# A change to a kernel

A Trainium2 kernel in raw Bass. Each change is traced through the code before it is run; then its result is given, and at the end why.

## The inputs

From the reference program:

~~~python
kernel_name = 'mk_vit_tower_d2_tok_img256_r4_cf2a62'
~~~

The reference program's inputs, by name, type and shape:

~~~text
x: float32 [4, 64, 64, 64]
L0_tok_qkv_w: float32 [192, 64]
L0_tok_qkv_b: float32 [192]
L0_tok_proj_w: float32 [64, 64]
L0_tok_proj_b: float32 [64]
L0_attn_W_qkv: float32 [192, 64]
L0_attn_W_proj: float32 [64, 64]
L0_attn_b_proj: float32 [64]
L0_attn_temperature: float32 [1]
L0_ffn_route_id: int32 [64]
L0_ffn_Wi: float32 [128, 64]
L0_ffn_bi: float32 [128]
L0_ffn_Wr: float32 [2, 16, 128, 128]
L0_ffn_br: float32 [2, 16, 128]
L0_ffn_Ws: float32 [2, 1, 128, 128]
L0_ffn_bs: float32 [2, 1, 128]
L0_ffn_Wo: float32 [64, 128]
L0_ffn_bo: float32 [64]
L1_attn_Wqkv: float32 [64, 192]
L1_attn_bqkv: float32 [192]
L1_ffn_weight: float32 [1, 8, 64, 64]
L1_ffn_proj_w: float32 [8, 64]
L1_ffn_proj_b: float32 [8]
L1_ffn_scale: float32 [1, 1, 64]
~~~

## The kernel

This version passes the check below. Parts that the changes do not touch are left out, as marked.

~~~python
from contextlib import ExitStack
import numpy as np
import concourse.bass as bass
from concourse import mybir
F32 = mybir.dt.float32
BF16 = mybir.dt.bfloat16
I32 = mybir.dt.int32
ALU = mybir.AluOpType
ACT = mybir.ActivationFunctionType
AX = mybir.AxisListType
P = 128
B, H, W, C = 4, 64, 64, 64
NH, HD = 8, 8
TOK = B * H * W
TILES = TOK // P
WIN = 8
QP = 4
NQ = QP * QP
HALF = 3
KS = QP + 2 * HALF
NKL = KS * KS
NKT = WIN * WIN
PW = W + 2 * HALF
CMOD = 12
NAUG = KS + CMOD + 1
BIG = 1.0e9
HID, NEXP, NLAY = 128, 16, 2
KL_ROWS = C + NAUG
NG = 8
EPS = 1e-5
ALPHA = 0.99
STRIPS = H // QP
GP = 4
def shape_tables():
# ... lines 35 to 37 left out
    d = ch % HD
    half = HD // 2
    freq = (1.0 / 10000.0 ** (np.arange(0, half, 2, dtype=np.float32) / half)).astype(np.float32)
    f = freq[(d % half) // 2]
    wpos = np.arange(WIN * W)
    pos = np.where((d < half)[:, None], (wpos // WIN % WIN)[None, :], (wpos % WIN)[None, :])
    ang = (pos.astype(np.float32) * f[:, None]).astype(np.float32)
    cos, sin = np.cos(ang), np.sin(ang) * np.where(d % 2 == 0, -1.0, 1.0)[:, None]
    scale = np.float32(HD ** -0.5)
    t["cos"] = np.concatenate([cos, cos * scale]).astype(np.float32)
    t["sin"] = np.concatenate([sin, sin * scale]).astype(np.float32)
    hq = np.arange(P)
    t["headmask"] = (hq[:, None] // NQ == ch[None, :] // HD).astype(np.float32)
    t["sel"] = (hq[:, None] % NQ == np.arange(NQ)[None, :]).astype(np.float32)
    t["onehot"] = np.repeat(np.eye(32, dtype=np.float32)[:, :, None], NKL, 2).reshape(32, -1)
    aug = np.zeros((STRIPS, NAUG, KS, PW), np.float32)
    for r in range(KS):
# ... lines 55 to 60 left out
    aug[STRIPS - 1, KS + CMOD, KS - HALF:, :] = 1
    t["kaug"] = aug.reshape(STRIPS, NAUG, KS * PW)
    qa = np.zeros((NAUG, QP, W), np.float32)
    for r in range(QP):
# ... lines 65 to 72 left out
    qa[KS + CMOD] = -BIG
    qa = qa.reshape(NAUG, QP, W // QP, QP).transpose(0, 2, 1, 3).reshape(NAUG, W // QP, 1, NQ)
    t["qaug"] = np.repeat(qa, NH, 2).reshape(NAUG, -1)
    i = np.arange(P, dtype=np.float64)
    dm = np.where(i[None, :] >= i[:, None], ALPHA ** (i[None, :] - i[:, None]), 0.0) / np.sqrt(C)
    t["decay"] = dm.astype(np.float32)
    t["decay_q"] = np.tile((ALPHA ** (i + 1) / np.sqrt(C))[None, :], (C, 2)).astype(np.float32)
    t["keep"] = np.repeat((np.arange(TOK // 256) % STRIPS != 0).astype(np.float32)[None, :], P, 0)
    t["decay_k"] = (ALPHA ** (P - 1 - i))[:, None].astype(np.float32)
    return t
def build(nc, a, out):
    ctx = ExitStack()
    with ctx:
        def sb(name, shape, dt=F32):
            return ctx.enter_context(nc.sbuf_tensor(name, shape, dt))
        def sem(name):
            return ctx.enter_context(nc.semaphore(name))
        bank = {n: ctx.enter_context(nc.psum_tensor("ps_" + n, [P, 512], F32)) for n in ("T", "J1", "AV", "OT")}
        double = [ctx.enter_context(nc.psum_tensor("ps_D%d" % n, [P, 1024], F32)) for n in range(2)]
        bank["J2"], bank["MX"] = double[0][:, 0:512], double[0][:, 512:1024]
        bank["S0"], bank["S1"] = double[1][:, 0:512], double[1][:, 512:1024]
        h = sb("h", [P, TILES, C])
        ident = sb("ident", [P, P])
        cos, sin = sb("cos", [P, 512]), sb("sin", [P, 512])
        headmask, sel = sb("headmask", [P, C]), sb("sel", [P, NQ])
        onehot_f = h[0:32, 0:32 * NKL // C, :].rearrange("p t c -> p (t c)")
        onehot = sb("onehot", [P, 32 * NKL], BF16)
        decay, decay_q, decay_k = sb("decay", [P, P]), sb("decay_q", [C, 256]), sb("decay_k", [P, 1])
        w_qk, w_qk_swap, w_v1, w_p1 = sb("w_qk", [P, 128]), sb("w_qk_swap", [P, 128]), sb("w_v1", [P, C]), sb("w_p1", [P, C])
        w_q2, w_k2, w_v2, w_p2 = sb("w_q2", [P, C]), sb("w_k2", [P, C]), sb("w_v2", [P, C]), sb("w_p2", [P, C])
        temp = sb("temp", [C, 1])
        w_i = sb("w_i", [P, HID])
        experts = sb("experts", [P, NLAY, NEXP + 1, HID + 1])
        shared = sb("shared", [P, NLAY, HID + 1])
        w_o, b_o, ones_row = sb("w_o", [P, C]), sb("b_o", [P, C]), sb("ones_row", [P, P])
        w_q3, w_k3, w_kv3 = sb("w_q3", [P, C]), sb("w_k3", [P, C]), sb("w_kv3", [P, 128])
        w_gate = sb("w_gate", [P, 3 * NG])
        w_bin, w_rest = sb("w_bin", [P, C * C * NG // P]), sb("w_rest", [P, C * C * NG // P])
        w_3 = sb("w_3", [P, 3, C * C * NG // P], BF16)
        w_parts = sb("w_parts", [P, C * C], BF16)
        pair_sel = sb("pair_sel", [P, 2], BF16)
        pair_f = sb("pair_f", [P, 2])
        scale_bc = sb("scale_bc", [P, C])
        route_i, route_f, route_ok, route_x = sb("route_i", [1, 64], I32), sb("route_f", [1, 64]), sb("route_ok", [1, 64]), sb("route_x", [1, 64], I32)
        minus_half = sb("minus_half", [P, 4])
        zeros = sb("zeros", [C, HALF * PW])
        xin = sb("xin", [P, 4, C])
        xT = sb("xT", [P, 512])
        t_cos, t_sin, rot = sb("t_cos", [P, 512]), sb("t_sin", [P, 512]), sb("rot", [P, 512])
        qexp = sb("qexp", [P, NH * 512])
        q_blocks = qexp[:, :].rearrange("k (p h q) -> k p h q", h=NH, q=NQ)
        kpatch, xpatch = sb("kpatch", [P, 2, 16 * NKL]), sb("xpatch", [P, 2, 16 * NKL])
        kst, xst = sb("kst", [P, KS * PW]), sb("xst", [C, KS * PW])
        vsb = sb("vsb", [P, 2, 16, P])
        m_sb, mT = sb("m_sb", [P, P]), sb("mT", [P, 2, P], BF16)
        prob = sb("prob", [P, 2, 512])
        rec, selr, msk = sb("rec", [P, 2, GP]), sb("selr", [P, 2, GP * NQ]), sb("msk", [P, 2, GP * C])
        aT = sb("aT", [P, 512])
        rstd_warm = sb("table_warm", [P, 1])
        xn = sb("xn", [P, 4, C])
        xpad, kpad, q_sb = sb("xpad", [P, WIN * PW]), sb("kpad", [C, WIN * PW]), sb("q_sb", [C, 512])
        xnT = [sb("xnT%d" % n, [P, 256]) for n in range(3)]
        ln_sb = {}
        for n, t in (("pre", 4), ("ffn", 2), ("ret", 2), ("bin", 2)):
            ln_sb[n] = (sb("stats_" + n, [P, t, 6]), sb("mv_" + n, [P, t, 2]), sb("veps_" + n, [P, t]), sb("rstd_" + n, [P, t]))
        xn_f, xn_r = sb("xn_f", [P, 2, C]), sb("xn_r", [P, 2, C])
        keep = sb("keep", [P, NSTRIP])
        hidT = sb("hidT", [P, 3, 256])
        w_exp = sb("w_exp", [P, NLAY, HID + 1])
        qk3, qd3 = sb("qk3", [P, 512]), sb("qd3", [P, 256])
        kd3, v3, sd3 = sb("kd3", [P, 2, C]), sb("v3", [P, 2, C]), sb("sd3", [P, 2, P])
        state = sb("state", [P, 2, C])
        xn2 = sb("xn2", [P, 2, 2, C])
        xb2 = sb("xb2", [P, 2, 256], BF16)
        g3 = sb("g3", [P, 2, 256], BF16)
        sgn, prod = sb("sgn", [P, 2, 1024], BF16), sb("prod", [P, 2, 1024], BF16)
        ys, yo = sb("ys", [P, 2, C]), sb("yo", [P, 2, C])
        kx_d = nc.dram_tensor("kx_d", (B, 2, C, PW * PW), F32, kind="Internal").ap()
        qs_d = nc.dram_tensor("qs_d", (C, TOK), F32, kind="Internal").ap()
# ... lines 152 to 157 left out
        s_parts = sem("gate_weights_split")
        s_moved = sem("gate_weight_parts_moved")
        def named(prefix, *names):
            return {n: sem(prefix + "_" + n) for n in names}
        def times(count, most=None):
            if isinstance(count, int):
                return max(min(count, most) if most else count, 0) + 1
            return count + 1
        s_settled = sem("settled")
        def settle(eng):
            eng.sem_inc(s_settled, 1)
        core = ("max_scores", "max_done", "maxT", "negmax", "scores", "exp_done", "av_done", "rec_done",
                "norm_done", "sel_done", "attn_out", "v_ps", "v_sb", "q_in", "k_in", "x_patch", "k_patch", "proj", "h_done")
        T1 = named("tok", "x_in", "xT_ps", "xT_sb", "qk_ps", "rope_mul", "rope", *core)
        T2 = named("loc", *core)
        L = named("pre", "stats", "mv", "veps", "rstd", "xn", "xT_ps", "xT_sb", "k_ps", "q_ps", "k_sb", "q_sb", "stored", "padded")
        FF = named("ffn", "stats", "mv", "veps", "rstd", "xn", "xT_ps", "xT_sb", "w_in", "hid_ps", "hid_sb", "out_ps", "h_done")
        RT = named("ret", "stats", "mv", "veps", "rstd", "xn", "xT_ps", "xT_sb", "qk_ps", "qk_sb", "kv_ps", "kd", "v", "qd", "s_ps",
                   "sd", "kv_sum", "state", "reset", "out_ps", "h_done")
        BN = named("bin", "stats", "mv", "veps", "rstd", "xn", "xT_ps", "xb", "xT_sb", "g_ps", "gates", "w_ps", "sign", "prod",
                   "y_part", "y_ps", "y_scaled", "y", "stored")
        def operand(buf, n, at, narrow):
            if narrow:
                return buf[:, at * n:(at + 1) * n].bitcast(BF16).rearrange("p (n e) -> p n e", e=2)[:, :, 1]
            return buf[:, at * n:(at + 1) * n]
        KL = C + NAUG
        q_half = [qexp[:, par * NH * 256:(par + 1) * NH * 256] for par in range(2)]
        def tok_at(p):
            return QP * (p // 2 % 2), WIN * (p // 4) + QP * (p % 2)
        def loc_at(p):
            return 0, QP * p
        TOKC = dict(nv=1, s=T1, nk=NKT, np=32, ng=8, credit=0, kv=P, at=tok_at,
                    q=lambda par, p, narrow: operand(qexp, P, p, narrow),
                    k=lambda par, p, narrow: operand(rot, NKT, p // 4, narrow), v=lambda par, p: vsb[:, par, p // 4, :])
        LOCC = dict(nv=2, s=T2, nk=NKL, np=16, ng=4, credit=4, kv=NKL, at=loc_at,
# ... lines 193 to 195 left out
        S = [bank["S0"], bank["S1"]]
        def inside(i):
            return i if not isinstance(i, int) or 0 <= i < NSTRIP else None
        def staggered(eng, strips):
            for j in range(3):
                strips(j, j % 2)
            with eng.Fori(3, NSTRIP - 1, 2) as j:
                strips(j, 1)
                strips(j + 1, 0)
            for j in range(NSTRIP - 1, NSTRIP + 3):
                strips(j, j % 2)
        def strips_ahead(eng, front, strip):
            front(0, 0)
            strip(0, 0, True)
            with eng.Fori(1, NSTRIP - 1, 2) as i:
                strip(i, 1, True)
                strip(i + 1, 0, True)
            strip(NSTRIP - 1, 1, False)
        NT = TOK // 512
        NS = TOK // 256
        block = ctx.enter_context(nc.Block())
        @block.sync
        def _(sp):
            loads = [(ident[:, :], a["ident"]), (cos[:, :], a["cos"]), (sin[:, :], a["sin"]), (headmask[:, :], a["headmask"]),
# ... lines 220 to 223 left out
                     (shared[:, :, :], a["shared"]), (w_o[:, :], a["w_o"]), (b_o[:, :], a["b_o"]),
                     (w_q3[:, :], a["w_q3"]), (w_k3[:, :], a["w_k3"]), (w_kv3[:, :], a["w_kv3"]), (w_gate[:, :], a["w_gate"]),
                     (w_bin[:, :], a["w_bin"]), (pair_f[:, :], a["pair"]), (scale_bc[:, :], a["scale"].broadcast_to((P, C))),
                     (route_i[:, :], a["route"]), (keep[:, :], a["keep"]), (experts[:, :, 0:NEXP, :], a["experts"])]
            for stage in (T1, T2, L, FF, RT, BN):
# ... lines 229 to 242 left out
            for b in range(B):
                for j in range(2):
                    for at in (0, (PW - HALF) * PW):
                        sp.dma_start(kx_d[b, j, :, at:at + HALF * PW], zeros[:, :]).then_inc(L["padded"], 16)
            with sp.Fori(0, B) as b:
                with sp.Fori(0, WIN) as w:
# ... lines 249 to 254 left out
                    sp.wait_ge(L["q_sb"], times((i + 1) * 2))
                    settle(sp)
                    sp.dma_start(dst[bass.ds(b * 2 + 1, 1), :, bass.ds((w * WIN + HALF) * PW, WIN * PW)].rearrange("a c n -> (a c) n"),
                                 xpad[0:C, :]).then_inc(L["stored"], 16)
                    sp.dma_start(dst[bass.ds(b * 2, 1), :, bass.ds((w * WIN + HALF) * PW, WIN * PW)].rearrange("a c n -> (a c) n"),
                                 kpad[:, :]).then_inc(L["stored"], 16)
                    sp.dma_start(qs_d[:, bass.ds(i * 512, 512)], q_sb[:, :]).then_inc(L["stored"], 16)
            sp.wait_ge(L["stored"], times(48 * NT))
            sp.wait_ge(L["padded"], times(16 * 4 * B))
            sp.wait_ge(T1["scores"], times(NT * TOKC["ng"]))
            for par in range(2):
                sp.dma_start(q_half[par][C:KL, :], a["qaug"]).then_inc(T2["q_in"], 16)
            def strip_in(b, s, par):
                i = b * STRIPS + s
                src = kx_d.rearrange("b j c n -> (b j) c n")
                sp.wait_ge(T2["x_patch"], times(i))
                settle(sp)
                sp.dma_start(xst[:, :], src[bass.ds(b * 2 + 1, 1), :, bass.ds(s * (QP * PW), KS * PW)].rearrange("a c n -> (a c) n")).then_inc(T2["k_in"], 16)
                sp.wait_ge(T2["k_patch"], times(i))
                settle(sp)
                sp.dma_start(kst[0:C, :], src[bass.ds(b * 2, 1), :, bass.ds(s * (QP * PW), KS * PW)].rearrange("a c n -> (a c) n")).then_inc(T2["k_in"], 16)
                sp.dma_start(kst[C:KL, :], a["kaug"][bass.ds(s, 1), :, :].rearrange("a c n -> (a c) n")).then_inc(T2["k_in"], 16)
                sp.wait_ge(T2["scores"], times(i * LOCC["ng"]))
                sp.wait_ge(T2["q_in"], times(i * 16 * NH + 32))
                for n in range(NH):
                    sp.dma_start(q_blocks[n * HD:(n + 1) * HD, 16 * par:16 * par + 16, n, :],
                                 qs_d[n * HD:(n + 1) * HD, bass.ds(i * 256, 256)].rearrange("d (p q) -> d p q", q=NQ)).then_inc(T2["q_in"], 16)
            with sp.Fori(0, B) as b:
                with sp.Fori(0, STRIPS // 2) as pair:
                    strip_in(b, pair * 2, 0)
                    strip_in(b, pair * 2 + 1, 1)
            sp.wait_ge(s_prep, 2)
            sp.wait_ge(s_route, 4)
            sp.wait_ge(s_parts, 5)
            for k in range(3):
                for g in range(NG):
                    r = P // NG
                    sp.dma_start(w_parts[k * NG + g:k * NG + g + 1, :].rearrange("a (r n) -> a r n", r=r), w_3[g * r:(g + 1) * r, k:k + 1, :]).then_inc(s_moved, 16)
            def weights_in(i):
                sp.wait_ge(FF["hid_sb"], times(i * 3))
                settle(sp)
                e = sp.value_load(route_x[0:1, bass.ds(i, 1)], min_val=0, max_val=NEXP)
                sp.dma_start(w_exp[:, :, :], experts[:, :, bass.ds(e, 1), :].rearrange("p l a n -> p l (a n)")).then_inc(FF["w_in"], 16)
            def store(i):
                sp.wait_ge(BN["y"], times(i + 1))
                settle(sp)
                sp.dma_start(o_v[:, bass.ds(i * 2, 2), :], yo[:, :, :]).then_inc(BN["stored"], 16)
            def stores(j):
                if not isinstance(j, int) or j < NS:
                    weights_in(j)
                if not isinstance(j, int) or j >= 4:
                    store(j - 4)
            for j in range(4):
                stores(j)
            with sp.Fori(4, NS) as j:
                stores(j)
            for j in range(NS, NS + 4):
                stores(j)
            sp.wait_ge(BN["stored"], times(16 * NS))
        @block.gpsimd
        def _(gp):
            fills = [(xT[:, :], 0.0), (aT[:, :], 0.0), (xnT[0][:, :], 0.0), (xnT[1][:, :], 0.0), (xnT[2][:, :], 0.0), (xT[C:C + 1, :], 1.0), (aT[C:C + 1, :], 1.0), (xnT[0][C:C + 1, :], 1.0), (xnT[1][C:C + 1, :], 1.0), (xnT[2][C:C + 1, :], 1.0),
                     (ones_row[:, :], 0.0), (ones_row[0:1, :], 1.0), (minus_half[:, :], -0.5), (zeros[:, :], 0.0), (xpad[:, :], 0.0),
                     (kpad[:, :], 0.0), (vsb[:, :, :, :], 0.0), (vsb[:, :, :, C:C + 1], 1.0), (qexp[:, :], 0.0), (onehot[:, :], 0.0),
                     (kpatch[:, :, :], 0.0), (xpatch[:, :, :], 0.0), (prob[:, :, :], 0.0), (qk3[:, :], 0.0), (qd3[:, :], 0.0), (state[:, :, :], 0.0),
                     (g3[:, :, :], 0.0), (w_parts[:, :], 0.0), (m_sb[:, :], 0.0), (experts[:, :, NEXP:NEXP + 1, :], 0.0)]
            assert len(fills) == NCONST
            for n, (dst, value) in enumerate(fills):
                if n:
                    gp.wait_ge(s_const, n)
                gp.memset(dst, value).then_inc(s_const, 1)
            gp.wait_ge(s_const, NCONST)
            def patches(buf, n):
                v = buf[0:n, :]
                return bass.AP(v.tensor, v.offset, [list(v.ap[0]), [QP, 16], [PW, KS], [1, KS]])
            def inv_std(name, q, i, after):
                _, _, veps, rstd = ln_sb[name]
                gp.wait_ge(after[0], times(*after[1:]))
                gp.wait_ge(q["veps"], times(i + 1))
                gp.tensor_tensor(rstd[:, :], veps[:, :], minus_half[:, 0:veps.shape[1]], ALU.pow).then_inc(q["rstd"], 1)
            with gp.Fori(0, NT) as i:
                inv_std("pre", L, i, (L["rstd"], i))
            def strip_patches(i, par):
                gp.wait_ge(T2["k_in"], times((i + 1) * 48))
                gp.wait_ge(T2["k_patch"], times(i))
                gp.wait_ge(T2["v_ps"], times(i * 2))
                settle(gp)
                gp.tensor_copy(xpatch[0:C, par, :].rearrange("c (p r w) -> c p r w", p=16, r=KS), patches(xst, C)).then_inc(T2["x_patch"], 1)
                gp.wait_ge(T2["scores"], times(i * LOCC["ng"]))
                settle(gp)
                gp.wait_ge(T2["x_patch"], times(i + 1))
                settle(gp)
                gp.tensor_copy(kpatch[0:KL, par, :].rearrange("c (p r w) -> c p r w", p=16, r=KS), patches(kst, KL)).then_inc(T2["k_patch"], 1)
# ... lines 348 to 350 left out
            def inv_stds(j):
                if not isinstance(j, int) or j < NS:
                    inv_std("ffn", FF, j, (BN["rstd"], j - 2))
                if not isinstance(j, int) or 1 <= j < NS + 1:
                    inv_std("ret", RT, j - 1, (FF["rstd"], j + 1, NS))
                if not isinstance(j, int) or j >= 2:
                    inv_std("bin", BN, j - 2, (RT["rstd"], j, NS))
# ... lines 358 to 364 left out
        def _(pe):
            def peak(c, i, par, g):
                q, nk, ng = c["s"], c["nk"], c["ng"]
                pe.wait_ge(q["max_done"], times(i * ng + g))
                for u in range(GP):
                    mm = pe.matmul(bank["MX"][:, u * nk:(u + 1) * nk], c["q"](par, g * GP + u, True), c["k"](par, g * GP + u, True),
                                   start=True, stop=True)
                mm.then_inc(q["max_scores"], 1)
            def turn_maxima(c, i):
                q = c["s"]
                pe.wait_ge(q["max_done"], times((i + 1) * c["ng"]))
                pe.wait_ge(q["negmax"], times(i))
                pe.transpose(bank["T"][:, 0:P], m_sb[:, :], ident[:, :]).then_inc(q["maxT"], 1)
            def attention(c, i, par, between=lambda g: None):
                q, nk, ng = c["s"], c["nk"], c["ng"]
                pe.wait_ge(q["negmax"], times(i + 1))
                def scores(g):
                    pe.wait_ge(q["exp_done"], times(i * ng + g + 1))
                    settle(pe)
                    for u in range(GP):
                        o = S[g % 2][0:nk, u * P:(u + 1) * P]
                        pe.matmul(o, c["k"](par, g * GP + u, False), c["q"](par, g * GP + u, False), start=True, stop=False)
                        mm = pe.matmul(o, onehot_v[:, g * GP + u, 0:nk], mT[:, par, :], start=False, stop=True)
                    mm.then_inc(q["scores"], 1)
                def values(g):
                    pe.wait_ge(q["exp_done"], times(i * ng + g + 3))
                    pe.wait_ge(q["norm_done"], times((i * ng + g) * 2))
                    for u in range(GP):
                        mm = pe.matmul(bank["AV"][:, u * P:(u + 1) * P], prob[0:c["kv"], g % 2, u * P:(u + 1) * P],
                                       c["v"](par, g * GP + u), start=True, stop=True)
                    mm.then_inc(q["av_done"], 1)
                def select(g):
                    pe.wait_ge(q["norm_done"], times((i * ng + g + 1) * 2))
                    if g == 0:
                        pe.wait_ge(q["attn_out"], times(i))
                        settle(pe)
                    for u in range(GP):
                        p = g * GP + u
                        r, w = c["at"](p)
                        o = bank["OT"][0:C, :].rearrange("c (r w) -> c r w", w=W)[:, r:r + QP, w:w + QP]
                        mm = pe.matmul(o, msk[:, g % 2, u * C:(u + 1) * C], selr[:, g % 2, u * NQ:(u + 1) * NQ], start=True, stop=True)
                    mm.then_inc(q["sel_done"], 1)
                for g in range(ng + 2):
                    if g < ng:
                        scores(g)
                    between(g)
                    if 1 <= g <= ng:
                        if g == 1:
                            pe.wait_ge(q["v_sb"], times((i + 1) * c["nv"]))
                        values(g - 1)
                    if g >= 2:
                        select(g - 2)
            def project(q, i, n, w):
                pe.wait_ge(q["attn_out"], times(i + 1))
                pe.wait_ge(q["h_done"], times(i))
                for t in range(n):
                    mm = pe.matmul(bank["J2"][:, t * C:(t + 1) * C], aT[:, t * P:(t + 1) * P], w[:, :], start=True, stop=True)
                mm.then_inc(q["proj"], 1)
            def turn(src, width, n, q, k):
                settle(pe)
                for t in range(n):
                    mm = pe.transpose(bank["T"][0:width, t * P:(t + 1) * P], src(t), ident[:, :])
                mm.then_inc(q[k], 1)
# ... lines 428 to 430 left out
            with pe.Fori(0, NT) as i:
# ... lines 432 to 435 left out
                pe.wait_ge(T1["h_done"], times(i))
                pe.matmul(bank["J1"][:, :], w_qk[:, :], xT[:, :], start=True, stop=True)
                pe.matmul(bank["J2"][:, :], w_qk_swap[:, :], xT[:, :], start=True, stop=True).then_inc(T1["qk_ps"], 1)
                pe.wait_ge(T1["attn_out"], times(i))
# ... lines 440 to 450 left out
            with pe.Fori(0, NT) as i:
# ... lines 452 to 457 left out
                settle(pe)
                pe.matmul(bank["J1"][0:C, :], w_k2[:, :], xw, start=True, stop=True).then_inc(L["k_ps"], 1)
                pe.matmul(bank["J2"][0:C, :], w_q2[:, :], xw, start=True, stop=True).then_inc(L["q_ps"], 1)
            pe.sem_inc(T2["scores"], LOCC["credit"])
            pe.sem_inc(T2["v_ps"], 2)
            def local_values(i, par, hf):
                pe.wait_ge(T2["x_patch"], times(i + 1))
                pe.wait_ge(T2["v_sb"], times(i * 2 + hf))
                settle(pe)
                for u in range(8):
                    p = hf * 8 + u
                    mm = pe.matmul(bank["J1"][0:NKL, u * C:(u + 1) * C], xpatch[:, par, p * NKL:(p + 1) * NKL], w_v2[:, :], start=True, stop=True)
                mm.then_inc(T2["v_ps"], 1)
            def front_part(i, par, g):
                if g in (0, 2):
                    local_values(i, par, g // 2)
                if g == 0:
                    pe.wait_ge(T2["k_patch"], times(i + 1))
                    pe.wait_ge(T2["q_in"], times((i + 1) * 16 * NH + 32))
                if g < LOCC["ng"]:
                    peak(LOCC, i, par, g)
                if g == LOCC["ng"]:
                    turn_maxima(LOCC, i)
            def front(i, par):
                for g in range(LOCC["ng"] + 1):
                    front_part(i, par, g)
            def strip(i, par, more):
                def between(g):
                    if more:
                        front_part(i + 1, 1 - par, g)
                    if g == 1 and not (isinstance(i, int) and i == 0):
                        project(T2, i - 1, 2, w_p2)
                attention(LOCC, i, par, between)
            strips_ahead(pe, front, strip)
            project(T2, NS - 1, 2, w_p2)
            pe.wait_ge(s_moved, 16 * 3 * NG + 2)
            def strips(j, par):
                f, r, g, q = (inside(j - k) for k in range(4))
                def weights(q, k, half):
                    pe.wait_ge(BN["sign"], times(q * 8 + k + 1))
                    for u in range(4):
                        mm = pe.matmul(double[k % 2][:, u * 256:(u + 1) * 256],
                                       w_parts[:, (k * 4 + u) * P:(k * 4 + u + 1) * P], g3[:, half, :], start=True, stop=True)
                    mm.then_inc(BN["w_ps"], 1)
                def reduce(k):
                    if k == 0:
                        pe.wait_ge(BN["y_scaled"], times(q))
                    pe.wait_ge(BN["prod"], times(q * 8 + k + 1))
                    for u in range(4):
                        for t in range(2):
                            mm = pe.matmul(bank["AV"][:, t * C + (k * 4 + u) * 2:t * C + (k * 4 + u) * 2 + 2],
                                           prod[:, k % 2, u * 256 + t * P:u * 256 + (t + 1) * P], pair_sel[:, :], start=True, stop=True)
                    mm.then_inc(BN["y_part"], 1)
                for k in range(8):
                    if k < 7 and q is not None:
                        weights(q, k + 1, 1 - par)
                    if k == 7 and g is not None:
                        pe.wait_ge(BN["gates"], times(g + 1))
                        weights(g, 0, par)
                    if k and q is not None:
                        reduce(k - 1)
                    if k == 0 and f is not None:
                        pe.wait_ge(FF["xn"], times((f + 1) * 2))
                        pe.wait_ge(RT["state"], times((f - 1) * 2, 2 * NS))
                        turn(lambda t: xn_f[:, t, :], C, 2, FF, "xT_ps")
                    if k == 1:
                        if f is not None:
                            pe.wait_ge(FF["xT_sb"], times(f + 1))
                            pe.wait_ge(FF["h_done"], times(f))
                            pe.matmul(bank["J1"][:, 0:256], w_i[:, :], xnT[0][:, :], start=True, stop=True).then_inc(FF["hid_ps"], 1)
                        if r is not None:
                            pe.wait_ge(RT["xn"], times((r + 1) * 2))
                            pe.wait_ge(FF["xT_sb"], times(r + 2, NS))
                            turn(lambda t: xn_r[:, t, :], C, 2, RT, "xT_ps")
                    if k == 2:
                        if f is not None:
                            pe.wait_ge(FF["w_in"], times((f + 1) * 16))
                            pe.wait_ge(FF["hid_sb"], times(f * 3 + 1))
                            pe.matmul(bank["J1"][:, 0:256], w_exp[:, 0, 0:HID], hidT[:, 0, :], start=True, stop=True).then_inc(FF["hid_ps"], 1)
                        if g is not None:
                            pe.wait_ge(BN["xn"], times((g + 1) * 2))
                            pe.wait_ge(RT["xT_sb"], times(g + 2, NS))
                            turn(lambda t: xn2[:, t, :, :], P, 2, BN, "xT_ps")
                        if r is not None:
                            pe.wait_ge(RT["xT_sb"], times(r + 1))
                            pe.wait_ge(RT["h_done"], times(r))
                            settle(pe)
                            pe.matmul(bank["OT"][0:C, 0:256], w_q3[:, :], xnT[1][:, :], start=True, stop=True)
                            pe.matmul(bank["OT"][0:C, 256:512], w_k3[:, :], xnT[1][:, :], start=True, stop=True).then_inc(RT["qk_ps"], 1)
                    if k == 3:
                        if g is not None:
                            pe.wait_ge(BN["xT_sb"], times(g + 1))
                            pe.wait_ge(FF["hid_sb"], times(g * 3 + 8, 3 * NS))
                            settle(pe)
                            pe.matmul(bank["J1"][0:3 * NG, 0:256], w_gate[:, :], xnT[2][:, :], start=True, stop=True).then_inc(BN["g_ps"], 1)
                        if r is not None:
                            pe.wait_ge(BN["xb"], times(r))
                            pe.wait_ge(BN["xT_sb"], times(r))
                            for t in range(2):
                                mm = pe.matmul(bank["T"][:, t * P:(t + 1) * P], xnT[1][:, t * P:(t + 1) * P], w_kv3[:, :], start=True, stop=True)
                            mm.then_inc(RT["kv_ps"], 1)
                        if f is not None:
                            pe.wait_ge(FF["hid_sb"], times(f * 3 + 2))
                            pe.wait_ge(BN["gates"], times(f - 1))
                            pe.matmul(bank["J1"][:, 0:256], w_exp[:, 1, 0:HID], hidT[:, 1, :], start=True, stop=True).then_inc(FF["hid_ps"], 1)
                    if k == 4:
                        if r is not None:
                            pe.wait_ge(RT["qk_sb"], times(r + 1))
                            for t in range(2):
                                mm = pe.matmul(bank["OT"][:, t * P:(t + 1) * P], qk3[:, 256 + t * P:256 + (t + 1) * P], qk3[:, t * P:(t + 1) * P],
                                               start=True, stop=True)
                            mm.then_inc(RT["s_ps"], 1)
                        if f is not None:
                            pe.wait_ge(FF["hid_sb"], times(f * 3 + 3))
                            for t in range(2):
                                pe.matmul(bank["J1"][:, t * C:(t + 1) * C], hidT[:, 2, t * P:(t + 1) * P], w_o[:, :], start=True, stop=False)
                                mm = pe.matmul(bank["J1"][:, t * C:(t + 1) * C], ones_row[:, :], b_o[:, :], start=False, stop=True)
                            mm.then_inc(FF["out_ps"], 1)
                    if k == 6 and r is not None:
                        pe.wait_ge(RT["kd"], times(r + 1))
                        pe.wait_ge(RT["v"], times(r + 1))
                        pe.wait_ge(RT["sd"], times(r + 1))
                        pe.wait_ge(RT["qd"], times(r + 1))
                        pe.wait_ge(RT["reset"], times(r + 1))
                        for t in range(2):
                            if t:
                                pe.wait_ge(RT["state"], times(r * 2 + 1))
                                settle(pe)
                            pe.matmul(bank["T"][0:C, 0:C], kd3[:, t, :], v3[:, t, :], start=True, stop=True).then_inc(RT["kv_sum"], 1)
# ... lines 587 to 593 left out
        def _(act):
            def neg_max(c, i, par):
                q = c["s"]
                act.wait_ge(q["maxT"], times(i + 1))
                act.wait_ge(q["scores"], times(i * c["ng"]))
                act.activation(mT[:, par, :], bank["T"][:, 0:P], ACT.Copy, scale=-1.0).then_inc(q["negmax"], 1)
            def attention(c, i, between=lambda g: None):
                q, nk, ng = c["s"], c["nk"], c["ng"]
                for g in range(ng):
                    act.wait_ge(q["scores"], times(i * ng + g + 1 + c["credit"]))
                    act.wait_ge(q["av_done"], times(i * ng + g + 1))
                    act.activation(prob[0:nk, g % 2, :], S[g % 2][0:nk, :], ACT.Exp).then_inc(q["exp_done"], 1)
                    between(g)
                act.wait_ge(q["sel_done"], times((i + 1) * ng + 2))
                act.wait_ge(q["proj"], times(i))
                n = c["np"] * NQ
                act.activation(aT[0:C, 0:n], bank["OT"][0:C, 0:n], ACT.Copy).then_inc(q["attn_out"], 1)
# ... lines 611 to 626 left out
            with act.Fori(0, NT) as i:
# ... lines 628 to 632 left out
                act.activation(kpad[:, :].rearrange("c (r w) -> c r w", w=PW)[:, :, HALF:HALF + W],
                               bank["J1"][0:C, :].rearrange("c (r w) -> c r w", w=W), ACT.Copy).then_inc(L["k_sb"], 1)
            def local_values(i, par, hf):
                act.wait_ge(T2["v_ps"], times(i * 2 + hf + 1 + 2))
                act.wait_ge(T2["av_done"], times((i - 1) * LOCC["ng"] + 2))
                act.activation(vsb[0:NKL, par, hf * 8:hf * 8 + 8, 0:C], bank["J1"][0:NKL, :].rearrange("p (n c) -> p n c", c=C), ACT.Copy).then_inc(T2["v_sb"], 1)
            def front(i, par):
                for hf in range(2):
                    local_values(i, par, hf)
                neg_max(LOCC, i, par)
            def strip(i, par, more):
                def between(g):
                    if more and g in (0, 2):
                        local_values(i + 1, 1 - par, g // 2)
                    if more and g == LOCC["ng"] - 1:
                        neg_max(LOCC, i + 1, 1 - par)
                attention(LOCC, i, between)
            strips_ahead(act, front, strip)
            def strips(j, par):
                f, r, g, q = (inside(j - k) for k in range(4))
                for k in range(8):
                    if q is not None:
                        act.wait_ge(BN["w_ps"], times(q * 8 + k + 1))
                        act.wait_ge(BN["prod"], times(q * 8 + k - 1))
                        act.activation(sgn[:, k % 2, :], double[k % 2][:, :], ACT.Sign).then_inc(BN["sign"], 1)
                    if k == 1:
                        if f is not None:
                            act.wait_ge(FF["xT_ps"], times(f + 1))
                            act.activation(xnT[0][0:C, :], bank["T"][0:C, 0:256], ACT.Copy).then_inc(FF["xT_sb"], 1)
                    if k == 2:
                        if f is not None:
                            act.wait_ge(FF["hid_ps"], times(f * 3 + 1))
                            act.wait_ge(FF["out_ps"], times(f))
                            act.activation(hidT[:, 0, :], bank["J1"][:, 0:256], ACT.Relu).then_inc(FF["hid_sb"], 1)
                        if r is not None:
                            act.wait_ge(RT["xT_ps"], times(r + 1))
                            act.activation(xnT[1][0:C, :], bank["T"][0:C, 0:256], ACT.Copy).then_inc(RT["xT_sb"], 1)
                    if k == 3:
                        if f is not None:
                            act.wait_ge(FF["hid_ps"], times(f * 3 + 2))
                            act.activation(hidT[:, 1, :], bank["J1"][:, 0:256], ACT.Relu, bias=w_exp[:, 0, HID:HID + 1]).then_inc(FF["hid_sb"], 1)
                        if g is not None:
                            act.wait_ge(BN["xT_ps"], times(g + 1))
                            act.wait_ge(BN["prod"], times((g - 1) * 8))
                            act.activation(xnT[2][0:C, :], bank["T"][0:C, 0:256], ACT.Copy).then_inc(BN["xT_sb"], 1)
                            act.activation(xb2[:, par, :], bank["T"][:, 0:256], ACT.Sign).then_inc(BN["xb"], 1)
                        if r is not None:
                            act.wait_ge(RT["qk_ps"], times(r + 1))
                            act.activation(qk3[0:C, :], bank["OT"][0:C, :], ACT.Copy).then_inc(RT["qk_sb"], 1)
                    if k == 4:
                        if f is not None:
                            act.wait_ge(FF["hid_ps"], times(f * 3 + 3))
                            act.activation(hidT[:, 2, :], bank["J1"][:, 0:256], ACT.Relu, bias=w_exp[:, 1, HID:HID + 1]).then_inc(FF["hid_sb"], 1)
                        if r is not None:
                            act.wait_ge(RT["kv_ps"], times(r + 1))
                            act.wait_ge(RT["kd"], times(r + 1))
                            act.activation(v3[:, :, :], bank["T"][:, 0:256].rearrange("p (t n) -> p t n", t=2)[:, :, C:2 * C], ACT.Copy).then_inc(RT["v"], 1)
            staggered(act, strips)
        @block.vector
        def _(dve):
            def maxima(c, i, g):
                q, nk, ng = c["s"], c["nk"], c["ng"]
                dve.wait_ge(q["maxT"], times(i))
                dve.wait_ge(q["max_scores"], times(i * ng + g + 1))
                dve.tensor_reduce(m_sb[:, g * GP:(g + 1) * GP], bank["MX"][:, 0:GP * nk].rearrange("p (u n) -> p u n", u=GP),
                                  AX.X, ALU.max).then_inc(q["max_done"], 1)
# ... lines 699 to 710 left out
            def moments(name, q, i, src):
                stats, mv, veps, _ = ln_sb[name]
                n = stats.shape[1]
                for t in range(n):
                    dve.bn_stats(stats[:, t, :], src(t)).then_inc(q["stats"], 1)
                for t in range(n):
                    dve.wait_ge(q["stats"], times(i * n + t + 1))
                    settle(dve)
                    dve.bn_aggr(mv[:, t, :], stats[:, t, :]).then_inc(q["mv"], 1)
                dve.wait_ge(q["mv"], times((i + 1) * n))
                dve.tensor_scalar(veps[:, :], mv[:, :, 1], EPS, None, ALU.add).then_inc(q["veps"], 1)
            def normalize(name, q, i, src, dst):
                _, mv, _, rstd = ln_sb[name]
                dve.wait_ge(q["rstd"], times(i + 1))
                dve.wait_ge(q["xT_ps"], times(i))
                for t in range(mv.shape[1]):
                    s = src(t)
                    d = dst(t)
                    if len(d.shape) == 3:
                        s = s.rearrange("p (a c) -> p a c", a=1).broadcast_to((P, 2, C))
                    dve.tensor_scalar(d, s, mv[:, t, 0:1], rstd[:, t:t + 1], ALU.subtract, ALU.mult).then_inc(q["xn"], 1)
            def rows(t0, n):
                return h[:, bass.ds(t0, n), :]
            def row(t0):
                return lambda t: h[:, bass.ds(t0 + t, 1), :].rearrange("p a c -> p (a c)")
# ... lines 736 to 755 left out
            dve.tensor_scalar(route_x[:, :], route_f[:, :], float(NEXP), None, ALU.add).then_inc(s_route, 1)
            dve.tensor_copy(w_3[:, 0, :], w_bin[:, :]).then_inc(s_parts, 1)
            dve.wait_ge(s_parts, 3)
            dve.tensor_tensor(w_rest[:, :], w_bin[:, :], w_3[:, 0, :], ALU.subtract).then_inc(s_moved, 1)
            dve.wait_ge(s_moved, 1)
            dve.tensor_copy(w_3[:, 1, :], w_rest[:, :]).then_inc(s_parts, 1)
            dve.wait_ge(s_parts, 4)
            dve.tensor_tensor(w_3[:, 2, :], w_rest[:, :], w_3[:, 1, :], ALU.subtract).then_inc(s_parts, 1)
            dve.tensor_copy(pair_sel[:, :], pair_f[:, :]).then_inc(s_moved, 1)
            with dve.Fori(0, NT) as i:
                dve.wait_ge(T1["qk_ps"], times(i + 1))
                dve.wait_ge(T1["q_in"], times(i * 16 * NH))
                dve.tensor_tensor(t_cos[:, :], bank["J1"][:, :], cos[:, :], ALU.mult).then_inc(T1["rope_mul"], 1)
                dve.tensor_tensor(t_sin[:, :], bank["J2"][:, :], sin[:, :], ALU.mult).then_inc(T1["rope_mul"], 1)
                dve.wait_ge(T1["rope_mul"], times((i + 1) * 2))
                dve.wait_ge(T1["scores"], times(i * TOKC["ng"]))
                dve.tensor_tensor(rot[0:C, :], t_cos[0:C, :], t_sin[0:C, :], ALU.add).then_inc(T1["rope"], 1)
                for pc in range(2):
                    def half(b):
                        return b[C:2 * C, :].rearrange("k (n r p c) -> k p n r c", n=16, r=QP, p=2)[:, pc, :, :, :]
                    dve.tensor_tensor(rot[C:2 * C, :].rearrange("k (n p r c) -> k p n r c", n=16, r=QP, p=2)[:, pc, :, :, :],
                                      half(t_cos), half(t_sin), ALU.add).then_inc(T1["rope"], 1)
                for g in range(TOKC["ng"]):
                    maxima(TOKC, i, g)
# ... lines 780 to 793 left out
            def front(i, par):
                for g in range(LOCC["ng"]):
                    maxima(LOCC, i, g)
            def residual(i):
                dve.wait_ge(T2["proj"], times(i + 1))
                dve.tensor_tensor(rows(i * 2, 2), bank["J2"][:, 0:128].rearrange("p (t c) -> p t c", t=2), rows(i * 2, 2), ALU.add).then_inc(T2["h_done"], 1)
            def strip(i, par, more):
                for g in range(LOCC["ng"] + 1):
                    if g < LOCC["ng"] and more:
                        maxima(LOCC, i + 1, g)
                    if g == 1 and not (isinstance(i, int) and i == 0):
                        residual(i - 1)
                    if g:
                        weigh(LOCC, i, g - 1)
# ... lines 808 to 810 left out
            def add_rows(i, ps, q):
                dve.tensor_tensor(rows(i * 2, 2), bank[ps][:, 0:128].rearrange("p (t c) -> p t c", t=2), rows(i * 2, 2), ALU.add).then_inc(q["h_done"], 1)
            def strips(j, par):
                f, r, g, q = (inside(j - k) for k in range(4))
                if f is not None:
                    moments("ffn", FF, f, row(f * 2))
                for k in range(8):
                    if q is not None:
                        dve.wait_ge(BN["sign"], times(q * 8 + k + 3))
                        dve.wait_ge(BN["y_part"], times(q * 8 + k - 1))
                        dve.tensor_tensor(prod[:, k % 2, :].rearrange("p (u n) -> p u n", u=4), sgn[:, k % 2, :].rearrange("p (u n) -> p u n", u=4),
                                          xb2[:, 1 - par:2 - par, :].broadcast_to((P, 4, 256)), ALU.mult).then_inc(BN["prod"], 1)
                    if k == 0:
                        if f is not None:
                            normalize("ffn", FF, f, row(f * 2), lambda t: xn_f[:, t, :])
                        if r is not None:
                            dve.wait_ge(FF["h_done"], times(r + 1))
                            settle(dve)
                            moments("ret", RT, r, row(r * 2))
                    if k == 1:
                        if r is not None:
                            normalize("ret", RT, r, row(r * 2), lambda t: xn_r[:, t, :])
                            dve.wait_ge(RT["state"], times(r * 2))
                            dve.tensor_scalar(state[0:C, 0, :], state[0:C, 0, :], keep[0:C, bass.ds(r, 1)], None, ALU.mult).then_inc(RT["reset"], 1)
                        if g is not None:
                            dve.wait_ge(RT["h_done"], times(g + 1))
                            settle(dve)
                            moments("bin", BN, g, row(g * 2))
                    if k == 2 and g is not None:
                        normalize("bin", BN, g, row(g * 2), lambda t: xn2[:, t, :, :])
                    if k == 3:
                        if g is not None:
                            dve.wait_ge(BN["g_ps"], times(g + 1))
                            dve.wait_ge(BN["w_ps"], times((g - 1) * 8))
                            dve.tensor_scalar(g3[0:3 * NG, par, :], bank["J1"][0:3 * NG, 0:256], 0.0, None, ALU.is_gt).then_inc(BN["gates"], 1)
                    if k == 4:
                        if r is not None:
                            dve.wait_ge(RT["kv_ps"], times(r + 1))
                            dve.wait_ge(RT["out_ps"], times(r))
                            dve.tensor_scalar(kd3[:, :, :], bank["T"][:, 0:256].rearrange("p (t n) -> p t n", t=2)[:, :, 0:C],
                                              decay_k[:, :], None, ALU.mult).then_inc(RT["kd"], 1)
                            dve.wait_ge(RT["qk_sb"], times(r + 1))
                            dve.tensor_tensor(qd3[0:C, :], qk3[0:C, 0:256], decay_q[:, :], ALU.mult).then_inc(RT["qd"], 1)
                    if k == 5:
                        if r is not None:
                            dve.wait_ge(RT["s_ps"], times(r + 1))
                            dve.tensor_tensor(sd3[:, :, :], bank["OT"][:, 0:256].rearrange("p (t n) -> p t n", t=2),
                                              decay[:, :].rearrange("p (a n) -> p a n", a=1).broadcast_to((P, 2, P)), ALU.mult).then_inc(RT["sd"], 1)
                        if f is not None:
                            dve.wait_ge(FF["out_ps"], times(f + 1))
                            add_rows(f, "J1", FF)
                    if k == 6 and r is not None:
                        for t in range(2):
                            dve.wait_ge(RT["kv_sum"], times(r * 2 + t + 1))
                            dve.wait_ge(RT["reset"], times(r + 1))
                            if t == 1:
                                dve.wait_ge(RT["state"], times(r * 2 + 1))
                                dve.wait_ge(RT["out_ps"], times(r + 1))
                            dve.scalar_tensor_tensor(out=state[0:C, 1 - t, :], in0=state[0:C, t, :], scalar=float(ALPHA ** P),
                                                     in1=bank["T"][0:C, 0:C], op0=ALU.mult, op1=ALU.add).then_inc(RT["state"], 1)
                        add_rows(r, "OT", RT)
                if q is not None:
                    dve.wait_ge(BN["y_part"], times((q + 1) * 8))
                    dve.wait_ge(BN["y"], times(q))
                    dve.tensor_tensor(ys[:, :, :], bank["AV"][:, 0:128].rearrange("p (t c) -> p t c", t=2),
                                      scale_bc[:, :].rearrange("p (a n) -> p a n", a=1).broadcast_to((P, 2, C)), ALU.mult).then_inc(BN["y_scaled"], 1)
                    dve.wait_ge(BN["y_scaled"], times(q + 1))
                    dve.wait_ge(BN["stored"], times(q * 16))
                    dve.tensor_tensor(yo[:, :, :], ys[:, :, :], rows(q * 2, 2), ALU.add).then_inc(BN["y"], 1)
            staggered(dve, strips)
NLOADS = 32
NSTRIP = TOK // 256
NCONST = 30
def _with_bias(w, b):
    return np.concatenate([w, b[None, :]], 0)
def kernel(x, L0_tok_qkv_w, L0_tok_qkv_b, L0_tok_proj_w, L0_tok_proj_b, L0_attn_W_qkv, L0_attn_W_proj, L0_attn_b_proj,
           L0_attn_temperature, L0_ffn_route_id, L0_ffn_Wi, L0_ffn_bi, L0_ffn_Wr, L0_ffn_br, L0_ffn_Ws, L0_ffn_bs, L0_ffn_Wo,
           L0_ffn_bo, L1_attn_Wqkv, L1_attn_bqkv, L1_ffn_weight, L1_ffn_proj_w, L1_ffn_proj_b, L1_ffn_scale):
    import concourse.bacc as _bacc
    from concourse.bass_utils import run_bass_kernel_spmd as _run
    n = np.asarray
    arr = {k: v for k, v in shape_tables().items()}
    arr["pair"] = (np.arange(P)[:, None] // C == np.arange(2)[None, :]).astype(np.float32)
    arr["x"] = n(x)
    w, b = n(L0_tok_qkv_w), n(L0_tok_qkv_b)
    order = np.concatenate([np.arange(C) + C, np.arange(C)])
    arr["w_qk"] = _with_bias(w[order].T, b[order])
    arr["w_qk_swap"] = _with_bias(w[order ^ 1].T, b[order ^ 1])
    arr["w_v1"] = _with_bias(w[2 * C:].T, b[2 * C:])
    arr["w_p1"] = _with_bias(n(L0_tok_proj_w).T, n(L0_tok_proj_b))
    w = n(L0_attn_W_qkv)
    arr["w_q2"], arr["w_k2"], arr["w_v2"] = w[:C].T, w[C:2 * C].T, w[2 * C:].T
    arr["w_p2"] = _with_bias(n(L0_attn_W_proj).T, n(L0_attn_b_proj))
    arr["temp"] = n(L0_attn_temperature).reshape(1, 1)
    arr["w_i"] = _with_bias(n(L0_ffn_Wi).T, n(L0_ffn_bi))
    wr, br, ws, bs = n(L0_ffn_Wr), n(L0_ffn_br), n(L0_ffn_Ws), n(L0_ffn_bs)
    arr["experts"] = np.concatenate([wr.transpose(3, 0, 1, 2), br.transpose(2, 0, 1)[..., None]], 3)
    arr["shared"] = np.concatenate([ws[:, 0].transpose(2, 0, 1), bs[:, 0].T[..., None]], 2)
    arr["w_o"], arr["b_o"] = n(L0_ffn_Wo).T, n(L0_ffn_bo).reshape(1, C)
    arr["route"] = n(L0_ffn_route_id).reshape(1, -1)
    w, b = n(L1_attn_Wqkv), n(L1_attn_bqkv)
    arr["w_q3"], arr["w_k3"] = _with_bias(w[:, :C], b[:C]), _with_bias(w[:, C:2 * C], b[C:2 * C])
    arr["w_kv3"] = _with_bias(w[:, C:], b[C:])
    g = _with_bias(n(L1_ffn_proj_w).T, n(L1_ffn_proj_b))
    arr["w_gate"] = np.concatenate([g, g, g], 1)
    arr["w_bin"] = n(L1_ffn_weight)[0].reshape(NG, C, C // 2, 2).transpose(0, 2, 3, 1).reshape(P, -1)
    arr["scale"] = n(L1_ffn_scale).reshape(1, C)
    nc = _bacc.Bacc("TRN2", target_bir_lowering=False, num_devices=1)
    arrays, aps = {}, {}
    for k in ("w_qk", "w_qk_swap", "w_v1", "w_p1", "w_q2", "w_k2", "w_v2", "w_p2", "w_i", "b_o", "w_q3", "w_k3", "w_kv3", "w_gate"):
        arr[k] = np.pad(arr[k], ((0, P - arr[k].shape[0]), (0, 0)))
    for k, v in arr.items():
        v = np.ascontiguousarray(v)
        arrays["in_" + k] = v
        aps[k] = nc.dram_tensor("in_" + k, v.shape, mybir.dt.from_np(v.dtype), kind="ExternalInput").ap()
    o = nc.dram_tensor("out_0", (B, H * W, C), F32, kind="ExternalOutput").ap()
    build(nc, aps, o)
    return _run(nc, [arrays], core_ids=[0]).results[0]["out_0"]
~~~

## The check

Each version is built for the chip and then run in the instruction-level simulator with its race detector on. The run must end, and the outputs must be finite and agree with the reference within bounds. A version can fail by a data race, a semaphore race, a deadlock, NaN or inf, wrong values, a read of memory that it has not written, or a refusal by the build. The simulator fills memory that was never written with NaN and refuses most reads of bytes that still belong to an earlier tile. The race detector takes semaphore waits and drains, with what follows from them, as order. Queue order serves between TensorE's matmuls and transposes, except in the row-tile case below; on another engine it does not order a compute instruction's write after an earlier compute instruction's read, whatever the distance. It also counts as data races, when nothing orders them, two engines on one PSUM bank and 32-partition quadrant, reads included; two matmuls from different row tiles of one tiling mode into one bank and quadrant; and two Pool instructions in which different Q7 cores both read or both write the same 16 partitions, the cores being counted from each operand's start partition. A wait on an engine's compute instruction covers its earlier compute instructions. Most reads of SBUF or PSUM bytes last written under another tensor's name are refused, padding included.

## Change 1, to the kernel above

~~~diff
--- before.py
+++ after.py
@@ -106,10 +106,10 @@
         shared = sb("shared", [P, NLAY, HID + 1])
         w_o, b_o, ones_row = sb("w_o", [P, C]), sb("b_o", [P, C]), sb("ones_row", [P, P])
         w_q3, w_k3, w_kv3 = sb("w_q3", [P, C]), sb("w_k3", [P, C]), sb("w_kv3", [P, 128])
-        w_gate = sb("w_gate", [P, 3 * NG])
+        w_gate = sb("w_gate", [P, P])
         w_bin, w_rest = sb("w_bin", [P, C * C * NG // P]), sb("w_rest", [P, C * C * NG // P])
         w_3 = sb("w_3", [P, 3, C * C * NG // P], BF16)
-        w_parts = sb("w_parts", [P, C * C], BF16)
+        w_parts = sb("w_parts", [P, C * C // 2], BF16)
         pair_sel = sb("pair_sel", [P, 2], BF16)
         pair_f = sb("pair_f", [P, 2])
         scale_bc = sb("scale_bc", [P, C])
@@ -286,10 +286,12 @@
             sp.wait_ge(s_prep, 2)
             sp.wait_ge(s_route, 4)
             sp.wait_ge(s_parts, 5)
-            for k in range(3):
-                for g in range(NG):
-                    r = P // NG
-                    sp.dma_start(w_parts[k * NG + g:k * NG + g + 1, :].rearrange("a (r n) -> a r n", r=r), w_3[g * r:(g + 1) * r, k:k + 1, :]).then_inc(s_moved, 16)
+            for v in range(2):
+                for k in range(3):
+                    for g in range(NG):
+                        r = g * (P // NG) + v * 8
+                        at = C * v + k * NG + g
+                        sp.dma_start(w_parts[at:at + 1, :].rearrange("a (r n) -> a r n", r=8), w_3[r:r + 8, k:k + 1, :]).then_inc(s_moved, 16)
             def weights_in(i):
                 sp.wait_ge(FF["hid_sb"], times(i * 3))
                 settle(sp)
@@ -490,14 +492,16 @@
                 attention(LOCC, i, par, between)
             strips_ahead(pe, front, strip)
             project(T2, NS - 1, 2, w_p2)
-            pe.wait_ge(s_moved, 16 * 3 * NG + 2)
+            pe.wait_ge(s_moved, 16 * 3 * NG * 2 + 2)
             def strips(j, par):
                 f, r, g, q = (inside(j - k) for k in range(4))
                 def weights(q, k, half):
                     pe.wait_ge(BN["sign"], times(q * 8 + k + 1))
-                    for u in range(4):
+                    for u in (0, 2, 1, 3):
+                        r = slice(C * (u // 2), C * (u // 2 + 1))
+                        n = k * 2 + u % 2
                         mm = pe.matmul(double[k % 2][:, u * 256:(u + 1) * 256],
-                                       w_parts[:, (k * 4 + u) * P:(k * 4 + u + 1) * P], g3[:, half, :], start=True, stop=True)
+                                       w_parts[r, n * P:(n + 1) * P], g3[r, half, :], start=True, stop=True)
                     mm.then_inc(BN["w_ps"], 1)
                 def reduce(k):
                     if k == 0:
@@ -549,7 +553,7 @@
                             pe.wait_ge(BN["xT_sb"], times(g + 1))
                             pe.wait_ge(FF["hid_sb"], times(g * 3 + 8, 3 * NS))
                             settle(pe)
-                            pe.matmul(bank["J1"][0:3 * NG, 0:256], w_gate[:, :], xnT[2][:, :], start=True, stop=True).then_inc(BN["g_ps"], 1)
+                            pe.matmul(bank["J1"][:, 0:256], w_gate[:, :], xnT[2][:, :], start=True, stop=True).then_inc(BN["g_ps"], 1)
                         if r is not None:
                             pe.wait_ge(BN["xb"], times(r))
                             pe.wait_ge(BN["xT_sb"], times(r))
@@ -842,7 +846,7 @@
                         if g is not None:
                             dve.wait_ge(BN["g_ps"], times(g + 1))
                             dve.wait_ge(BN["w_ps"], times((g - 1) * 8))
-                            dve.tensor_scalar(g3[0:3 * NG, par, :], bank["J1"][0:3 * NG, 0:256], 0.0, None, ALU.is_gt).then_inc(BN["gates"], 1)
+                            dve.tensor_scalar(g3[:, par, :], bank["J1"][:, 0:256], 0.0, None, ALU.is_gt).then_inc(BN["gates"], 1)
                     if k == 4:
                         if r is not None:
                             dve.wait_ge(RT["kv_ps"], times(r + 1))
@@ -912,8 +916,8 @@
     arr["w_q3"], arr["w_k3"] = _with_bias(w[:, :C], b[:C]), _with_bias(w[:, C:2 * C], b[C:2 * C])
     arr["w_kv3"] = _with_bias(w[:, C:], b[C:])
     g = _with_bias(n(L1_ffn_proj_w).T, n(L1_ffn_proj_b))
-    arr["w_gate"] = np.concatenate([g, g, g], 1)
-    arr["w_bin"] = n(L1_ffn_weight)[0].reshape(NG, C, C // 2, 2).transpose(0, 2, 3, 1).reshape(P, -1)
+    arr["w_gate"] = np.concatenate([np.pad(np.concatenate([g, g, g], 1), ((0, 0), (0, C - 3 * NG)))] * 2, 1)
+    arr["w_bin"] = n(L1_ffn_weight)[0].reshape(NG, C, C // 8, 2, 2, 2).transpose(0, 3, 2, 4, 5, 1).reshape(P, -1)
     arr["scale"] = n(L1_ffn_scale).reshape(1, C)
     nc = _bacc.Bacc("TRN2", target_bir_lowering=False, num_devices=1)
     arrays, aps = {}, {}
~~~

### Trace

1. The diff, hunk by hunk.
 - Allocation: `w_gate` goes from [P, 24] to [P, 128] F32, and `w_parts` from [P, 4096] to [P, 2048] BF16.
 - SP: 48 DMAs instead of 24 from `w_3` into `w_parts`, on `s_moved`.
 - PE: the final `s_moved` wait rises to 770. `weights` issues u in order 0, 2, 1, 3, with 64-row slices of `w_parts` and `g3`, into `double[k % 2]`.
 - PE: the gate matmul writes all 128 partitions of J1 columns 0:256.
 - DVE: `is_gt` reads all of J1[:, 0:256] and writes `g3[:, par, :]`.
 - Host: `w_gate` becomes two padded copies, and `w_bin` gets a new order.

2. Space and shapes. `w_parts` falls from 8192 to 4096 bytes per partition and `w_gate` grows by 416 bytes, so the total falls. On the host, [g, g, g] is (65, 24). Padding by 64 - 24 = 40 gives (65, 64), and the list doubled and concatenated gives (65, 128). The later pad loop names `w_gate` and makes it (128, 128), matching `w_gate[:, :]` in the loads.

3. The DMAs. `r = g * 16 + v * 8` and `at = 64 * v + k * 8 + g`.
 - First: v=0, k=0, g=0 moves `w_3[0:8, 0]` to row 0.
 - Middle: v=0, k=2, g=7 moves `w_3[112:120, 2]` to row 23.
 - Last: v=1, k=2, g=7 moves rows 120:128 to row 87.
 Each moves 8 x 256 = 2048 elements, exactly one row. Destinations are distinct. Every step over partitions sits in dim 0 of the source, and the destination has one partition, so the addressing rule for SBUF-side DMAs holds.

4. Do the rows carry the right weights? The old column block n of 128 held output pair n, and `reduce` puts block u of step k at columns `(k * 4 + u) * 2`, so block u must hold pair 4k + u. The new reshape is (8, 64, 8, 2, 2, 2), with the output index split as (k, v, e, o). Transpose (0, 3, 2, 4, 5, 1) gives (g, v, k, e, o, c). Each (g, v) holds 8*2*2*64 = 2048 elements, or 8 rows of `w_bin`, which agrees with r. Inside, block n = 2k + e. PE takes v = u // 2 and e = u % 2, so the pair is 4k + 2v + e = 4k + u. For k=0, u=2, it reads rows 64:128, block 0, pair 2. For k=7, u=3, block 15, pair 31. The partition inside a block is o * 64 + c, which `pair_sel` and `xb2` expect.

5. `s_moved`. There are 48 * 16 = 768 increments by DMA plus two by DVE: `w_rest` and `pair_sel`. The total is 770, and PE waits 16*3*8*2 + 2 = 770, so it needs every one. Can the DMAs satisfy `dve.wait_ge(s_moved, 1)`? SP issues them after `s_parts` reaches 5, and DVE raises that only after its own wait of 1. They cannot. DVE's second increment may mix with them, but only the full total is waited for.

6. Unwritten rows. Matmuls read `w_parts` rows 0:64 and 64:128. Rows 24:64 and 88:128 come from `gp.memset` of `w_parts[:, :]`, one of the 30 fills, which now covers the smaller tensor. The order of fill against DMA lies in the wait on `s_prep` and in left-out lines that the diff does not touch; the rows it now reaches are covered by the same single memset. `g3` rows 24:64 and 88:128 come from J1 columns whose weights are zero: 0 > 0 is 0, finite. Rows 64:88 repeat gates 0:24 thrice, matching the three weight parts at 64 + k*8 + g. Each tile still sums the same 24 products.

7. Row tiles. K=64 at partition 0 and at partition 64 are different row tiles of one mode. The Trainium skill's PSUM page says such writes into one bank and quadrant collide. Which bank does each u hit? `double` is [P, 1024] F32, two banks. u=0 and 1 fall in bytes 0 to 2047, the first bank, both from rows 0:64. u=2 and 3 fall in the second bank, both from rows 64:128. So in the order 0, 2, 1, 3, neighbours u=0 and u=2 use different banks, as do 2 and 1, and 1 and 3. The pairing holds for every k and both `double` tensors, so steps k and k+2 meet only their own row tile in each bank. `reduce` and the transposes use 128 rows, another mode, and go to AV and T. The earlier J2, MX, S0 and S1 writers printed are not half-array tiles at row 64.

8. `start=True` on u=1 clears the bits of a bank holding u=0's result. Only bits are cleared, not data, and nothing accumulates there. Each instruction writes 256 columns within one bank.

9. Completion. `mm.then_inc(BN["w_ps"], 1)` sits on u=3. The tensor engine page says matmuls start and finish in program order, even across tiles, and the check lets a wait cover earlier instructions. ACT's Sign over 1024 columns is therefore ordered after all four.

10. Operand legality. Stationary [64, 128] and moving [64, 256] are both BF16 and start at the same partition, 0 or 64. Row tile starts of 0 and 64 are allowed here. The output starts at 0 with 128 partitions.

11. J1, now touched in all quadrants by the gate. Take j=2: f=2, g=0. PE waits `FF["hid_sb"]` for 0*3 + 8 = 8, which is f*3 + 2, so both earlier Relu reads of J1 are done. The next J1 matmul of f waits `BN["gates"]`, times(1), so DVE has read. At j=10, g=8: 32 = 3*10 + 2, the same. At j=NS, f is None and the cap gives 3*NS. The output of f=NS-1 in J1 is read by `add_rows`. PE waited at k=1 for `RT["xn"]` of r=NS-1, and DVE issues that after `FF["h_done"]` reaches NS, so the read is over. At j=NS+1, the wait for gates at k=7 of the trip before closes the previous gate read.

12. `g3` reuse. DVE waits `BN["w_ps"]` for (g-1)*8 before writing parity par. For g=2 that is 8, all of strip 0, the last user of that half. For g=NS-1 it covers strip NS-3. PE waits for gates g+1 before `weights(g, 0, par)`, so both 64-row slices are written, by one instruction. The other parity stays for `weights(q, ...)`.

13. `double` reuse. `weights` still waits for `BN["sign"]` once before its four matmuls, whatever their order. DVE's wait of k+3 for the same sign shows a credit of two, so sign k-2 has read both banks.

14. Weighing. No fault was found in layout, counts, J1 reuse or `g3`. The riskiest new access is two row tiles writing PSUM side by side, closed by `r = slice(C * (u // 2), C * (u // 2 + 1))` against the output `u * 256`, which ties each row tile to its own bank. What remains is some doubt over the build's treatment of operands at partition 64. The forecast is a pass.

Verdict before the run: it passes the check (chance of passing: 90 in 100).

### Result

The version passed the check. It also gave the right result on a Trainium2 chip.

## Why change 1 passed

A near version failed with a data race:

~~~text
PsumBankConflict: PSUM bank conflict (core 0): PE WRITE(ps_D0) and the earlier PE WRITE(ps_D0) both use PSUM bank 4, partitions 0-31, and nothing orders them: the earlier instruction is PE instruction #12315 and engine PE is only synchronized with PE instructions through #12309. PSUM collision: two Tensor Engine matmuls from different row tiles (stationary operands at SBUF partitions 0 and 32, tiling mode 32x128) write the same PSUM bank quadrant (partitions 0-127 and 0-127) without ordering. The PE array runs different row tiles of one tiling mode concurrently; on trn2 this is NRT error 1004 (PSUM_COLLISION) at 4 or more fp32 columns per matmul and silently wrong sums at 1-2 columns.
[cut]
~~~

From that version to this one (the hunks that bear on the fault; 4 others are left out):

~~~diff
--- before.py
+++ after.py
@@ -499,7 +499,8 @@
                     pe.wait_ge(BN["sign"], times(q * 8 + k + 1))
                     for u in (0, 2, 1, 3):
-                        r = slice(32 * u, 32 * (u + 1))
+                        r = slice(C * (u // 2), C * (u // 2 + 1))
+                        n = k * 2 + u % 2
                         mm = pe.matmul(double[k % 2][:, u * 256:(u + 1) * 256],
-                                       w_parts[r, k * P:(k + 1) * P], g3[r, half, :], start=True, stop=True)
+                                       w_parts[r, n * P:(n + 1) * P], g3[r, half, :], start=True, stop=True)
                     mm.then_inc(BN["w_ps"], 1)
                 def reduce(k):
~~~

The new risk is that half-array matmuls at stationary partitions 0 and 64 run as different row tiles. The PSUM page of the Trainium skill and the check both forbid two of those in one bank and quadrant unordered. Each `double[k % 2]` is [P, 1024] F32, two banks of 512 columns. With `r = slice(C * (u // 2), C * (u // 2 + 1))` and output `u * 256`, u=0 and 1 use rows 0:64 and the first bank; u=2 and 3 use rows 64:128 and the second. Each bank meets one row tile only, and within one row tile queue order serves.

The near version had `r = slice(32 * u, 32 * (u + 1))`: four row tiles for two banks. There u=0 (partition 0) and u=1 (partition 32) both wrote the first bank of `double[0]`. The message names exactly this: `ps_D0`, bank 4, stationary partitions 0 and 32, mode 32x128. The order `(0, 2, 1, 3)` was already in that version, so spacing alone did not order them; the bank-to-tile pairing does. The data follows the same split: `n = k * 2 + u % 2`, `at = C * v + k * NG + g` and the new `w_bin` transpose give pair 4k + u.

The trace in hindsight. The forecast was right, and step 7 decided it: it ties u=0, 1 to rows 0:64 and one bank, and u=2, 3 to rows 64:128 and the other. Two phrases of step 6 are false. Its "J1 columns whose weights are zero" should be J1 partitions 24:64 and 88:128, fed by zero columns of `w_gate`. Its "Rows 64:88 repeat gates 0:24 thrice" should say that rows 64:88 repeat rows 0:24 once, each holding the 8 gates three times. Neither slip changes the outcome. Step 6 leaned on left-out lines for the order of fill and DMA. The result settles that order for the simulator, and the doubt about operands at partition 64: the build took them, and the chip run gave the right result.

To carry over. When a full-array matmul is split into row slices that run as separate row tiles, list for each matmul its stationary start partition and its PSUM bank, and check that no bank and quadrant is written from two row tiles of one tiling mode without a wait or an explicit drain. Alternating the issue order is neither.
